# A change to a kernel

A Trainium2 kernel in Tile. Each change is traced through the code before it is run; then its result is given, and at the end why.

## The inputs

From the reference program:

~~~python
kernel_name = 'mk_adj_resnorm_d2_adj_512_ad221b'
def setup_inputs(seed: int = 0):
    np.random.seed(seed)
    _w = jnp.asarray
    def _rec_inputs():
        import jax
        import jax.numpy as jnp
        _gk = jax.random.key(seed)
        x = -0.0003929 + 0.9999 * jax.random.normal(jax.random.fold_in(_gk, 1), (64, 256, 512), jnp.float32)
        _w = (1.0 + jnp.arange(256, dtype=jnp.float32)) ** -0.5
        _w = _w / _w.mean()
        _pij = jnp.clip(0.125 * _w[:, None] * _w[None, :], 0.0, 1.0)
        _a = jax.random.uniform(jax.random.fold_in(_gk, 2), (64, 256, 256)) < _pij
        _a = jnp.logical_or(_a, jnp.swapaxes(_a, -1, -2))
        _a = jnp.logical_or(_a, jnp.eye(256, dtype=bool))
        _af = _a.astype(jnp.float32)
        _af = _af * jax.random.uniform(jax.random.fold_in(_gk, 3), (64, 256, 256), jnp.float32, 0.05, 1)
        adj = _af
        _nm = jnp.ones((64, 256), dtype=bool)
        nodemask = jnp.where(_nm, 1.0, 0.0).astype(jnp.float32)
        return x, adj, nodemask
    x, adj, nodemask = _rec_inputs()
    def _L0_gnn_setup():
        import jax, jax.numpy as jnp
        import numpy as np
        B, N, F_IN, F_HID, F_OUT = (32, 1024, 512, 512, 512)
        def _gcn_layer(x, adj, W, b):
            support = jnp.einsum('bnf,fh->bnh', x, W)
            return jnp.einsum('bnm,bmh->bnh', adj, support) + b
        key = jax.random.key(seed)
        ks = jax.random.split(key, 8)
        def xavier(k, fan_in, fan_out):
            bound = float(np.sqrt(6.0 / (fan_in + fan_out)))
            return jax.random.uniform(k, (fan_in, fan_out), jnp.float32, -bound, bound)
        return {'batch_graph': jax.random.normal(ks[0], (B, N, F_IN), jnp.float32), 'adj': jax.random.uniform(ks[1], (B, N, N), jnp.float32), 'W1': xavier(ks[2], F_IN, F_HID), 'b1': jnp.zeros((F_HID,), jnp.float32), 'W2': xavier(ks[3], F_HID, F_HID), 'b2': jnp.zeros((F_HID,), jnp.float32), 'W3': xavier(ks[4], F_HID, F_OUT), 'b3': jnp.zeros((F_OUT,), jnp.float32)}
    _L0_gnn_all = _L0_gnn_setup()
    _L0_gnn_in = {k: v for k, v in _L0_gnn_all.items() if k in ('W1', 'b1', 'W2', 'b2', 'W3', 'b3', )}
    del _L0_gnn_all
    def _L1_gnn_setup():
        import jax, jax.numpy as jnp
        import numpy as np
        B, N, IN_DIM, ATT_DIM = (2, 8192, 512, 512)
        key = jax.random.key(seed)
        k1, k2, k3, k4 = jax.random.split(key, 4)
        X = jax.random.normal(k1, (B, N, IN_DIM), dtype=jnp.float32)
        adj = jax.random.uniform(k2, (B, N, N), dtype=jnp.float32)
        mask = jnp.ones((B, N), dtype=jnp.float32)
        Wqk = jax.random.normal(k3, (IN_DIM, 2 * ATT_DIM), dtype=jnp.float32) / np.sqrt(IN_DIM)
        Wv = jax.random.normal(k4, (IN_DIM, IN_DIM), dtype=jnp.float32) / np.sqrt(IN_DIM)
        return {'X': X, 'adj': adj, 'mask': mask, 'Wqk': Wqk, 'Wv': Wv}
    _L1_gnn_all = _L1_gnn_setup()
    _L1_gnn_in = {k: v for k, v in _L1_gnn_all.items() if k in ('Wqk', 'Wv', )}
    del _L1_gnn_all
    return {
        "x": x,
        "adj": adj,
        "nodemask": nodemask,
        "L0_gnn_W1": _L0_gnn_in["W1"],
        "L0_gnn_b1": _L0_gnn_in["b1"],
        "L0_gnn_W2": _L0_gnn_in["W2"],
        "L0_gnn_b2": _L0_gnn_in["b2"],
        "L0_gnn_W3": _L0_gnn_in["W3"],
        "L0_gnn_b3": _L0_gnn_in["b3"],
        "L1_gnn_Wqk": _L1_gnn_in["Wqk"],
        "L1_gnn_Wv": _L1_gnn_in["Wv"],
    }
~~~

## The kernel

This version passes the check below.

~~~python
import math
from contextlib import ExitStack
import concourse.bass as bass
import concourse.tile as tile
from concourse import mybir
from concourse.masks import make_identity
from concourse._compat import with_exitstack
FP = mybir.dt.float32
AF = mybir.ActivationFunctionType
OP = mybir.AluOpType
AX = mybir.AxisListType
P = 128
PAIR = 2
G = PAIR
@with_exitstack
def gcn_then_graph_attention(ctx: ExitStack, tc: tile.TileContext, xT, xN, adjT, mask, W1, b1, W2, b2, W3, b3,
                             WqT, WkT, Wv, out):
    nc = tc.nc
    NPAIR = xT.shape[0]
    N, D = 256, 512
    NH, DC = N // P, D // P
    HD = D // 2
    EPS = 1e-5
    ISCALE = 1.0 / math.sqrt(D)
    KEYS = ("T1", "T2", "T3", "T4")
    const = ctx.enter_context(tc.tile_pool(name="const", bufs=1))
    pool = ctx.enter_context(tc.tile_pool(name="work", bufs=1))
    small = ctx.enter_context(tc.tile_pool(name="small", bufs=4))
    psum = ctx.enter_context(tc.tile_pool(name="psum", bufs=8, space=bass.MemoryType.PSUM))
    def bank(shape=(P, G, N)):
        return psum.tile(list(shape), FP, name="ps", tag="ps")
    def tmp():
        return pool.tile([P, D], FP, name="tmp", bufs=6)
    def add(o, a, b):
        nc.vector.tensor_tensor(o, a, b, op=OP.add)
    def padd(o, a, b, op=OP.add):
        nc.gpsimd.tensor_tensor(o, a, b, op=op)
    def load_xT(i):
        t = pool.tile([P, DC, G, N], FP, name="xT", bufs=1)
        nc.sync.dma_start(t, xT[i].rearrange("p (c g n) -> p c g n", c=DC, g=G))
        return [t[:, :2], t[:, 2:]]
    def load_adj(i):
        t = pool.tile([P, NH, G, N], FP, name="aT", bufs=2)
        nc.sync.dma_start(t, adjT[i].rearrange("p (k g n) -> p k g n", k=NH, g=G))
        return t
    def load_x(i):
        t = pool.tile([P, G, NH, D], FP, name="x", tag="x", bufs=1)
        nc.sync.dma_start(t, xN[i].rearrange("p (g h f) -> p g h f", g=G, h=NH))
        return t
    def b_sums(B, Ts, eng):
        sub = OP.subtract
        eng.tensor_tensor(Ts[0], B[1], B[0], op=sub)
        eng.tensor_tensor(Ts[1], B[3], Ts[0], op=sub)
        eng.tensor_tensor(Ts[2], B[3], B[1], op=sub)
        eng.tensor_tensor(Ts[3], B[2], Ts[1], op=sub)
    def halves(t, w):
        return t[:, :w], t[:, w:]
    def shaped(shape):
        t = tmp()
        return t.rearrange("p (a b) -> p a b", a=shape[1]) if len(shape) == 3 else t
    def seven(mm, shape, c11, c12, c21, c22, plus=None):
        x = bank(shape)
        mm(1, x, True)
        t1 = shaped(shape)
        nc.scalar.copy(t1, x)
        if plus is not None:
            padd(t1, t1, plus[0])
        yield
        v = bank(shape)
        mm(7, v, True)
        yield
        mm(6, x, False)
        u = shaped(shape)
        nc.scalar.copy(u, x)
        yield
        y = bank(shape)
        mm(2, y, True)
        c11(y, t1)
        yield
        mm(5, x, False)
        q = shaped(shape)
        nc.scalar.copy(q, x)
        if plus is not None:
            padd(q, q, plus[2])
            padd(u, u, plus[1])
        c22(v, q)
        yield
        mm(3, x, False)
        c12(x)
        yield
        mm(4, v, False)
        c21(v, u)
        yield
    def load_w(w, n):
        q = []
        for k in range(2):
            for j in range(2):
                if (k, j) == (0, 1):
                    t = tmp().rearrange("p (c f) -> p c f", c=2)
                else:
                    t = const.tile([P, 2, HD], FP, name=f"w{n}_{k}{j}")
                q.append(t)
                nc.sync.dma_start(t, w[k * HD:(k + 1) * HD, j * HD:(j + 1) * HD].rearrange("(c p) f -> p c f", p=P))
        ts = [const.tile([P, 2, HD], FP, name=f"w{n}_{s}") for s in KEYS]
        b_sums(q, ts, nc.vector)
        return {1: q[0], 2: q[2], 3: q[3], 4: ts[3], 5: ts[0], 6: ts[1], 7: ts[2]}
    xTs = load_xT(0)
    wl = [load_w(W1, 1)]
    aT0 = load_adj(0)
    bcol = []
    for n, b in ((1, b1), (2, b2)):
        t = const.tile([P, DC], FP, name=f"b{n}")
        nc.sync.dma_start(t, b)
        bcol.append(t)
    wl.append(load_w(W2, 2))
    wl.append(load_w(W3, 3))
    b3b = const.tile([P, D], FP, name="b3b")
    nc.sync.dma_start(b3b, b3.partition_broadcast(P))
    mask_t = const.tile([P, NH, NPAIR * G], FP, name="mask_t")
    nc.sync.dma_start(mask_t, mask.rearrange("p (h b) -> p h b", h=NH))
    mask_s = const.tile([P, NH, NPAIR * G], FP, name="mask_s")
    nc.vector.tensor_scalar(mask_s, mask_t, ISCALE, None, op0=OP.mult)
    ident = const.tile([P, P], FP, name="ident")
    make_identity(nc, ident)
    eps = const.tile([P, 1], FP, name="eps")
    nc.vector.memset(eps, EPS)
    mv = {}
    def make_m():
        qk = []
        for name, w in (("q", WqT), ("k", WkT)):
            qk.append([])
            for d in range(DC):
                if name == "k":
                    t = pool.tile([P, D], FP, name="wkT", tag="sup", bufs=7)
                elif d % 2 == 0:
                    two = pool.tile([P, 2, D], FP, name="wqT", tag="act", bufs=4)
                    t = two[:, 0]
                else:
                    t = two[:, 1]
                nc.sync.dma_start(t, w[d * P:(d + 1) * P, :])
                qk[-1].append(t)
        m = [pool.tile([P, 2, D], FP, name="m0", tag="v", bufs=2), const.tile([P, 2, D], FP, name="m1")]
        v0 = const.tile([P, 2, D], FP, name="v0")
        nc.sync.dma_start(v0, Wv[:HD].rearrange("(c p) f -> p c f", p=P))
        v1 = const.tile([P, 2, D], FP, name="v1")
        nc.sync.dma_start(v1, Wv[HD:].rearrange("(c p) f -> p c f", p=P))
        yield
        for f in range(DC):
            pt = bank((P, D))
            for d in range(DC):
                for j in range(DC):
                    nc.tensor.matmul(pt[:, j * P:(j + 1) * P], lhsT=qk[0][d][:, f * P:(f + 1) * P],
                                     rhs=qk[1][d][:, j * P:(j + 1) * P], start=(d == 0 and j == 0),
                                     stop=(d == DC - 1), skip_group_check=True)
            nc.scalar.copy(m[f // 2][:, f % 2, :], pt)
            yield
        ts = [const.tile([P, 2, D], FP, name=f"mv_{s}") for s in KEYS]
        b_sums((v0, m[0], v1, m[1]), ts, nc.gpsimd)
        mv.update({1: v0, 2: v1, 3: m[1], 4: ts[3], 5: ts[0], 6: ts[1], 7: ts[2]})
        yield
    def a_sums(blk, shape):
        S = [pool.tile(list(shape), FP, name="S", tag="S", bufs=6) for _ in range(4)]
        sub = OP.subtract
        padd(S[2], blk(0, 0), blk(1, 0), sub)
        padd(S[0], blk(1, 0), blk(1, 1))
        padd(S[1], S[0], blk(0, 0), sub)
        padd(S[3], blk(0, 1), S[1], sub)
        return {1: blk(0, 0), 2: blk(0, 1), 4: blk(1, 1), 5: S[0], 6: S[1], 7: S[2], 3: S[3]}
    def support(hT, w):
        src = a_sums(lambda h, k: hT[k][:, :, :, h * P:(h + 1) * P], (P, 2, G, P))
        C = [[pool.tile([P, G, HD], FP, name="sup", tag="sup", bufs=7) for _ in range(2)] for _ in range(2)]
        def mm(n, ps, first):
            for g in range(G):
                for c in range(2):
                    nc.tensor.matmul(ps[:, g], lhsT=src[n][:, c, g], rhs=w[n][:, c], start=(first and g == 0 and c == 0),
                                     stop=(g == G - 1 and c == 1), skip_group_check=True)
        yield from seven(mm, (P, G, HD), lambda y, t: add(C[0][0], y, t), lambda x: nc.scalar.copy(C[0][1], x),
                         lambda v, t: add(C[1][0], v, t), lambda v, t: add(C[1][1], v, t))
        return C
    def aggregate(C, aT, b):
        hT = [pool.tile([P, 2, G, N], FP, name="hT", tag="act", bufs=4) for _ in range(2)]
        for c in range(DC):
            ps = bank()
            for g in range(G):
                for k in range(NH):
                    nc.tensor.matmul(ps[:, g], lhsT=C[k][c // 2][:, g, (c % 2) * P:(c % 2 + 1) * P],
                                     rhs=aT[:, k, g], start=(g == 0 and k == 0), stop=(g == G - 1 and k == NH - 1),
                                     skip_group_check=True)
            nc.scalar.activation(hT[c // 2][:, c % 2], ps, AF.Relu, bias=b[:, c:c + 1])
            yield
        return hT
    def adj_sums(aT):
        S = pool.tile([P, 4, G, P], FP, name="aS", bufs=1)
        blk = lambda i, k: aT[:, k, :, i * P:(i + 1) * P]
        sub = OP.subtract
        padd(S[:, 0], blk(1, 0), blk(1, 1))
        padd(S[:, 1], S[:, 0], blk(0, 0), sub)
        padd(S[:, 2], blk(0, 0), blk(1, 0), sub)
        padd(S[:, 3], blk(0, 1), S[:, 1], sub)
        return {1: blk(0, 0), 2: blk(0, 1), 4: blk(1, 1), 5: S[:, 0], 6: S[:, 1], 7: S[:, 2], 3: S[:, 3]}
    def adj_times(aS, B, c11, c12, c21, c22, plus=None):
        Ts = [pool.tile([P, G, HD], FP, name="T", tag="T", bufs=4) for _ in range(4)]
        b_sums((B[0][0], B[0][1], B[1][0], B[1][1]), Ts, nc.gpsimd)
        mov = {1: B[0][0], 2: B[1][0], 3: B[1][1], 4: Ts[3], 5: Ts[0], 6: Ts[1], 7: Ts[2]}
        def mm(n, ps, first):
            for g in range(G):
                nc.tensor.matmul(ps[:, g], lhsT=aS[n][:, g], rhs=mov[n][:, g], start=(first and g == 0),
                                 stop=(g == G - 1), skip_group_check=True)
        yield from seven(mm, (P, G, HD), c11, c12, c21, c22, plus=plus)
    def stats(src):
        st = small.tile([P, NH, 6], FP, name="st")
        mvt = small.tile([P, NH, 2], FP, name="mv")
        for h in range(NH):
            nc.vector.bn_stats(st[:, h, :], src[:, h, :])
            nc.vector.bn_aggr(mvt[:, h, :], st[:, h, :])
        sd = small.tile([P, NH], FP, name="sd")
        nc.scalar.activation(sd, mvt[:, :, 1], AF.Sqrt, bias=eps)
        rs = small.tile([P, NH], FP, name="rs")
        nc.vector.reciprocal(rs, sd)
        return mvt, rs
    def layernorm(t):
        mvt, rs = stats(t)
        for h in range(NH):
            nc.vector.tensor_scalar(t[:, h, :], t[:, h, :], mvt[:, h, 0:1], rs[:, h:h + 1],
                                    op0=OP.subtract, op1=OP.mult)
    def softmax_rows(w):
        pw = bank((G, N))
        for h in range(NH):
            nc.tensor.transpose(pw[:, h * P:(h + 1) * P], w[:, h, :], ident)
        nmax = small.tile([G, 1], FP, name="nmax")
        nc.vector.tensor_reduce(nmax, pw, AX.X, OP.max, negate=True)
        e = small.tile([G, N], FP, name="e", bufs=1)
        tot = small.tile([G, 1], FP, name="tot")
        nc.scalar.activation(e, pw, AF.Exp, bias=nmax, accum_out=tot)
        rtot = small.tile([G, 1], FP, name="rtot")
        nc.vector.reciprocal(rtot, tot)
        sm = small.tile([G, N], FP, name="smx", bufs=1)
        nc.vector.tensor_scalar(sm, e, rtot, None, op0=OP.mult)
        return sm
    def softmax_cols(sm):
        ps = bank((P, NH, G))
        for h in range(NH):
            nc.tensor.transpose(ps[:, h, :], sm[:, h * P:(h + 1) * P], ident[:G, :G])
        s = small.tile([P, NH, G], FP, name="s", bufs=2)
        nc.vector.tensor_copy(s, ps)
        return s
    def front(i, hT, aT):
        C = yield from support(hT, wl[0])
        nxt = load_xT(i + 1) if i + 1 < NPAIR else None
        hT = yield from aggregate(C, aT, bcol[0])
        C = yield from support(hT, wl[1])
        hT = yield from aggregate(C, aT, bcol[1])
        return hT, nxt
    def back(i, hT, aT, prev):
        x = load_x(i)
        if prev is not None:
            sm = softmax_rows(prev[2])
        src = support(hT, wl[2])
        for _ in range(3):
            next(src)
            yield
        for g in range(G):
            for h in range(NH):
                padd(x[:, g, h, :], x[:, g, h, :], b3b)
        if prev is not None:
            s = softmax_cols(sm)
            for g in range(G):
                finish(i - 1, g, prev, s)
        C = yield from src
        aS = adj_sums(aT)
        r = pool.tile([P, G, NH, D], FP, name="r", bufs=1)
        xb = lambda h, j: x[:, :, h, j * HD:(j + 1) * HD]
        rb = lambda h, j: r[:, :, h, j * HD:(j + 1) * HD]
        yield from adj_times(aS, C, lambda y, t: add(rb(0, 0), y, t), lambda x: add(rb(0, 1), x, xb(0, 1)),
                             lambda v, t: add(rb(1, 0), v, t), lambda v, t: add(rb(1, 1), v, t),
                             plus=(xb(0, 0), xb(1, 0), xb(1, 1)))
        tr = pool.tile([P, 4, NH, 2, 32, 2, G], FP, name="tr", bufs=1)
        x1T = pool.tile([P, NH, 2, P, 2, G], FP, name="x1T", bufs=1)
        for g in range(G):
            layernorm(r[:, g])
            for h in range(NH):
                for k in range(2):
                    nc.vector.transpose(tr[:, :, h, k, :, :, g].rearrange("p q j c -> p c q j"),
                                        r[:, g, h, k * HD:(k + 1) * HD].rearrange("p (c q j) -> p c q j", c=2, q=4))
        for q in range(4):
            for a in range(4):
                nc.sync.dma_start(x1T[q * 32:(q + 1) * 32, :, :, a * 32:(a + 1) * 32].rearrange("p h k j c g -> p (h k) (j c g)"),
                                  tr[a * 32:(a + 1) * 32, q].rearrange("p h k j c g -> p (h k) (j c g)"))
        yield 8
        xm = pool.tile([P, G, NH, D], FP, name="xm", tag="x", bufs=1)
        for h in range(NH):
            for g in range(G):
                b = i * G + g
                nc.scalar.activation(xm[:, g, h, :], r[:, g, h, :], AF.Copy, scale=mask_t[:, h, b:b + 1])
        xmb = [[xm[:, :, h, j * HD:(j + 1) * HD] for j in range(2)] for h in range(2)]
        src = a_sums(lambda h, k: x1T[:, h, k], (P, P, 2, G))
        gt = pool.tile([P, NH, G, D], FP, name="gt", bufs=1)
        gb = lambda h, j: gt[:, h, :, j * HD:(j + 1) * HD]
        w = small.tile([P, NH, G], FP, name="w", bufs=2)
        vs = [None] * G
        def attention(g):
            b = i * G + g
            v = pool.tile([P, NH, D], FP, name="v", tag="v", bufs=2)
            def mm(n, ps, first):
                for c in range(2):
                    nc.tensor.matmul(ps, lhsT=src[n][:, :, c, g], rhs=mv[n][:, c], start=(first and c == 0),
                                     stop=(c == 1), skip_group_check=True)
            def score(y, h):
                prod = tmp()
                nc.vector.scalar_tensor_tensor(prod, y, mask_s[:, h, b:b + 1], gt[:, h, g, :], op0=OP.mult,
                                               op1=OP.mult, accum_out=w[:, h, g:g + 1])
            def c22(ps, t):
                y = tmp()
                add(y, ps, t)
                score(y, 1)
            vs[g] = v
            yield from seven(mm, (P, D), lambda y, t: add(v[:, 0, :], y, t), lambda x: score(x, 0),
                             lambda ps, t: add(v[:, 1, :], ps, t), c22)
        yield from adj_times(aS, xmb, lambda y, t: add(gb(0, 0), y, t), lambda x: nc.scalar.copy(gb(0, 1), x),
                             lambda v, t: add(gb(1, 0), v, t), lambda v, t: add(gb(1, 1), v, t))
        for g in range(G):
            yield from attention(g)
        return r, vs, w
    def finish(i, g, prev, s):
        r, vs, _ = prev
        for h in range(NH):
            nc.vector.scalar_tensor_tensor(vs[g][:, h, :], vs[g][:, h, :], s[:, h, g:g + 1], r[:, g, h, :],
                                           op0=OP.mult, op1=OP.add)
        layernorm(vs[g])
        nc.sync.dma_start(out[i, :, g * NH * D:(g + 1) * NH * D].rearrange("p (h f) -> p h f", h=NH), vs[g])
    def run(*gens):
        res = [None] * len(gens)
        live = {k: 0 for k in range(len(gens))}
        while live:
            k = min(live, key=live.get)
            try:
                hold = next(gens[k])
                live[k] += 1 + (hold or 0)
            except StopIteration as e:
                res[k] = e.value
                del live[k]
        return res
    aTs = aT0
    state = prev = None
    for i in range(NPAIR + 1):
        gens = []
        if i < NPAIR:
            aT = aT0 if i == 0 else load_adj(i)
            gens.append(front(i, xTs, aT))
        if i == 0:
            gens.append(make_m())
        else:
            gens.append(back(i - 1, state[0], state[1], prev))
        res = run(*gens)
        if i > 0:
            prev = res[-1]
        if i < NPAIR:
            hT, xTs = res[0]
            state = (hT, aT)
    sm = softmax_rows(prev[2])
    s = softmax_cols(sm)
    for g in range(G):
        finish(NPAIR - 1, g, prev, s)
def kernel(**inputs):
    import numpy as np
    import concourse.bacc as bacc
    from concourse.bass_utils import run_bass_kernel_spmd
    a = {k: np.asarray(v) for k, v in inputs.items()}
    B, N, D = a["x"].shape
    NP = B // PAIR
    x6 = a["x"].reshape(NP, PAIR, 2, P, D)
    aj = a["adj"].reshape(NP, PAIR, N, 2, P)
    D2 = a["L1_gnn_Wqk"].shape[1] // 2
    col = lambda b: b.reshape(D // P, P).T
    feeds = {
        "xT": a["x"].reshape(NP, PAIR, N, D // P, P).transpose(0, 4, 3, 1, 2).reshape(NP, P, -1),
        "xN": x6.transpose(0, 3, 1, 2, 4).reshape(NP, P, -1),
        "adjT": aj.transpose(0, 4, 3, 1, 2).reshape(NP, P, -1),
        "mask": a["nodemask"].reshape(B, 2, P).transpose(2, 1, 0).reshape(P, -1),
        "W1": a["L0_gnn_W1"], "b1": col(a["L0_gnn_b1"]), "W2": a["L0_gnn_W2"], "b2": col(a["L0_gnn_b2"]),
        "W3": a["L0_gnn_W3"], "b3": a["L0_gnn_b3"],
        "WqT": a["L1_gnn_Wqk"][:, :D2].T, "WkT": a["L1_gnn_Wqk"][:, D2:].T, "Wv": a["L1_gnn_Wv"],
    }
    nc = bacc.Bacc("TRN2", target_bir_lowering=False, num_devices=1)
    arrays, args = {}, []
    for name, v in feeds.items():
        v = np.ascontiguousarray(v)
        arrays[f"in_{name}"] = v
        args.append(nc.dram_tensor(f"in_{name}", v.shape, mybir.dt.from_np(v.dtype), kind="ExternalInput").ap())
    args.append(nc.dram_tensor("out_0", (NP, P, PAIR * 2 * D), FP, kind="ExternalOutput").ap())
    with tile.TileContext(nc) as tc:
        gcn_then_graph_attention(tc, *args)
    r = run_bass_kernel_spmd(nc, [arrays], core_ids=[0])
    o = r.results[0]["out_0"].reshape(NP, P, PAIR, 2, D)
    return np.ascontiguousarray(o.transpose(0, 2, 3, 1, 4).reshape(B, N, D))
~~~

## The check

Each version is built for the chip and then run in the instruction-level simulator with its race detector on. The run must end, and the outputs must be finite and agree with the reference within bounds. A version can fail by a data race, a semaphore race, a deadlock, NaN or inf, wrong values, a read of memory that it has not written, or a refusal by the build. The simulator fills memory that was never written with NaN and refuses most reads of bytes that still belong to an earlier tile. Tile gives a tile its slot at its first write; tiles of one tag take their slots in the order in which the code first writes them, while other ready work may be reordered; a deadlock over slots is found when the kernel is built.

## Change 1, to the kernel above

~~~diff
--- before.py
+++ after.py
@@ -25,8 +25,11 @@
     KEYS = ("T1", "T2", "T3", "T4")
     const = ctx.enter_context(tc.tile_pool(name="const", bufs=1))
     pool = ctx.enter_context(tc.tile_pool(name="work", bufs=1))
-    small = ctx.enter_context(tc.tile_pool(name="small", bufs=4))
+    small = ctx.enter_context(tc.tile_pool(name="small", bufs=2))
+    dram = ctx.enter_context(tc.tile_pool(name="dram", bufs=2, space=bass.MemoryType.DRAM))
     psum = ctx.enter_context(tc.tile_pool(name="psum", bufs=8, space=bass.MemoryType.PSUM))
+    E = mybir.EngineType
+    ctx.enter_context(tc.manual_schedule(engines={E.PE, E.DVE, E.Activation, E.Pool, E.SP}))
     def bank(shape=(P, G, N)):
         return psum.tile(list(shape), FP, name="ps", tag="ps")
     def tmp():
@@ -49,12 +52,10 @@
         return t
     def b_sums(B, Ts, eng):
         sub = OP.subtract
+        eng.tensor_tensor(Ts[2], B[3], B[1], op=sub)
         eng.tensor_tensor(Ts[0], B[1], B[0], op=sub)
         eng.tensor_tensor(Ts[1], B[3], Ts[0], op=sub)
-        eng.tensor_tensor(Ts[2], B[3], B[1], op=sub)
         eng.tensor_tensor(Ts[3], B[2], Ts[1], op=sub)
-    def halves(t, w):
-        return t[:, :w], t[:, w:]
     def shaped(shape):
         t = tmp()
         return t.rearrange("p (a b) -> p a b", a=shape[1]) if len(shape) == 3 else t
@@ -93,9 +94,9 @@
         yield
     def load_w(w, n):
         q = []
-        for k in range(2):
+        for k in (1, 0):
             for j in range(2):
-                if (k, j) == (0, 1):
+                if (k, j) == (1, 1):
                     t = tmp().rearrange("p (c f) -> p c f", c=2)
                 else:
                     t = const.tile([P, 2, HD], FP, name=f"w{n}_{k}{j}")
@@ -126,19 +127,12 @@
     nc.vector.memset(eps, EPS)
     mv = {}
     def make_m():
-        qk = []
-        for name, w in (("q", WqT), ("k", WkT)):
-            qk.append([])
-            for d in range(DC):
-                if name == "k":
-                    t = pool.tile([P, D], FP, name="wkT", tag="sup", bufs=7)
-                elif d % 2 == 0:
-                    two = pool.tile([P, 2, D], FP, name="wqT", tag="act", bufs=4)
-                    t = two[:, 0]
-                else:
-                    t = two[:, 1]
+        wq = pool.tile([P, DC, D], FP, name="wqT", tag="r", bufs=1)
+        qk = [[wq[:, d] for d in range(DC)],
+              [pool.tile([P, D], FP, name="wkT", tag="T", bufs=4) for _ in range(DC)]]
+        for d in range(DC):
+            for t, w in ((qk[0][d], WqT), (qk[1][d], WkT)):
                 nc.sync.dma_start(t, w[d * P:(d + 1) * P, :])
-                qk[-1].append(t)
         m = [pool.tile([P, 2, D], FP, name="m0", tag="v", bufs=2), const.tile([P, 2, D], FP, name="m1")]
         v0 = const.tile([P, 2, D], FP, name="v0")
         nc.sync.dma_start(v0, Wv[:HD].rearrange("(c p) f -> p c f", p=P))
@@ -158,16 +152,19 @@
         b_sums((v0, m[0], v1, m[1]), ts, nc.gpsimd)
         mv.update({1: v0, 2: v1, 3: m[1], 4: ts[3], 5: ts[0], 6: ts[1], 7: ts[2]})
         yield
-    def a_sums(blk, shape):
-        S = [pool.tile(list(shape), FP, name="S", tag="S", bufs=6) for _ in range(4)]
+    def a_sums(blk, part=None):
+        S = [pool.tile([P, 2, G, P], FP, name="S", tag="S", bufs=11) for _ in range(4)]
         sub = OP.subtract
-        padd(S[2], blk(0, 0), blk(1, 0), sub)
-        padd(S[0], blk(1, 0), blk(1, 1))
-        padd(S[1], S[0], blk(0, 0), sub)
-        padd(S[3], blk(0, 1), S[1], sub)
-        return {1: blk(0, 0), 2: blk(0, 1), 4: blk(1, 1), 5: S[0], 6: S[1], 7: S[2], 3: S[3]}
-    def support(hT, w):
-        src = a_sums(lambda h, k: hT[k][:, :, :, h * P:(h + 1) * P], (P, 2, G, P))
+        def first():
+            padd(S[2], blk(0, 0), blk(1, 0), sub)
+        def rest(n=3):
+            padd(S[0], blk(1, 0), blk(1, 1))
+            padd(S[1], S[0], blk(0, 0), sub)
+            padd(S[3], blk(0, 1), S[1], sub)
+        return {1: blk(0, 0), 2: blk(0, 1), 4: blk(1, 1), 5: S[0], 6: S[1], 7: S[2], 3: S[3]}, first, rest
+    def lower_first(hT):
+        return lambda h, k: hT[1 - k][:, :, :, h * P:(h + 1) * P]
+    def support(src, w):
         C = [[pool.tile([P, G, HD], FP, name="sup", tag="sup", bufs=7) for _ in range(2)] for _ in range(2)]
         def mm(n, ps, first):
             for g in range(G):
@@ -179,7 +176,8 @@
         return C
     def aggregate(C, aT, b):
         hT = [pool.tile([P, 2, G, N], FP, name="hT", tag="act", bufs=4) for _ in range(2)]
-        for c in range(DC):
+        src, first, rest = a_sums(lower_first(hT))
+        for c in (2, 3, 0, 1):
             ps = bank()
             for g in range(G):
                 for k in range(NH):
@@ -187,8 +185,12 @@
                                      rhs=aT[:, k, g], start=(g == 0 and k == 0), stop=(g == G - 1 and k == NH - 1),
                                      skip_group_check=True)
             nc.scalar.activation(hT[c // 2][:, c % 2], ps, AF.Relu, bias=b[:, c:c + 1])
+            if c == 3:
+                first()
+            if c == 1:
+                rest()
             yield
-        return hT
+        return src
     def adj_sums(aT):
         S = pool.tile([P, 4, G, P], FP, name="aS", bufs=1)
         blk = lambda i, k: aT[:, k, :, i * P:(i + 1) * P]
@@ -198,31 +200,25 @@
         padd(S[:, 2], blk(0, 0), blk(1, 0), sub)
         padd(S[:, 3], blk(0, 1), S[:, 1], sub)
         return {1: blk(0, 0), 2: blk(0, 1), 4: blk(1, 1), 5: S[:, 0], 6: S[:, 1], 7: S[:, 2], 3: S[:, 3]}
-    def adj_times(aS, B, c11, c12, c21, c22, plus=None):
+    def t_sums(B):
         Ts = [pool.tile([P, G, HD], FP, name="T", tag="T", bufs=4) for _ in range(4)]
         b_sums((B[0][0], B[0][1], B[1][0], B[1][1]), Ts, nc.gpsimd)
+        return Ts
+    def adj_times(aS, B, Ts, c11, c12, c21, c22, plus=None):
         mov = {1: B[0][0], 2: B[1][0], 3: B[1][1], 4: Ts[3], 5: Ts[0], 6: Ts[1], 7: Ts[2]}
         def mm(n, ps, first):
             for g in range(G):
                 nc.tensor.matmul(ps[:, g], lhsT=aS[n][:, g], rhs=mov[n][:, g], start=(first and g == 0),
                                  stop=(g == G - 1), skip_group_check=True)
         yield from seven(mm, (P, G, HD), c11, c12, c21, c22, plus=plus)
-    def stats(src):
-        st = small.tile([P, NH, 6], FP, name="st")
-        mvt = small.tile([P, NH, 2], FP, name="mv")
-        for h in range(NH):
-            nc.vector.bn_stats(st[:, h, :], src[:, h, :])
-            nc.vector.bn_aggr(mvt[:, h, :], st[:, h, :])
-        sd = small.tile([P, NH], FP, name="sd")
-        nc.scalar.activation(sd, mvt[:, :, 1], AF.Sqrt, bias=eps)
-        rs = small.tile([P, NH], FP, name="rs")
-        nc.vector.reciprocal(rs, sd)
-        return mvt, rs
-    def layernorm(t):
-        mvt, rs = stats(t)
-        for h in range(NH):
-            nc.vector.tensor_scalar(t[:, h, :], t[:, h, :], mvt[:, h, 0:1], rs[:, h:h + 1],
-                                    op0=OP.subtract, op1=OP.mult)
+    def row_stats(st, src):
+        nc.vector.bn_stats(st, src)
+    def inv_std(mvt):
+        rs = small.tile([P, NH, G], FP, name="rs")
+        nc.vector.tensor_scalar(rs, mvt[:, :, :, 1], EPS, -0.5, op0=OP.add, op1=OP.pow)
+        nb = small.tile([P, NH, G], FP, name="nb")
+        nc.vector.scalar_tensor_tensor(nb, mvt[:, :, :, 0], -1.0, rs, op0=OP.mult, op1=OP.mult)
+        return rs, nb
     def softmax_rows(w):
         pw = bank((G, N))
         for h in range(NH):
@@ -234,9 +230,8 @@
         nc.scalar.activation(e, pw, AF.Exp, bias=nmax, accum_out=tot)
         rtot = small.tile([G, 1], FP, name="rtot")
         nc.vector.reciprocal(rtot, tot)
-        sm = small.tile([G, N], FP, name="smx", bufs=1)
-        nc.vector.tensor_scalar(sm, e, rtot, None, op0=OP.mult)
-        return sm
+        nc.vector.tensor_scalar(e, e, rtot, None, op0=OP.mult)
+        return e
     def softmax_cols(sm):
         ps = bank((P, NH, G))
         for h in range(NH):
@@ -244,57 +239,75 @@
         s = small.tile([P, NH, G], FP, name="s", bufs=2)
         nc.vector.tensor_copy(s, ps)
         return s
-    def front(i, hT, aT):
-        C = yield from support(hT, wl[0])
+    def front(i, hT, src, aT):
+        C = yield from support(src, wl[0])
         nxt = load_xT(i + 1) if i + 1 < NPAIR else None
-        hT = yield from aggregate(C, aT, bcol[0])
-        C = yield from support(hT, wl[1])
-        hT = yield from aggregate(C, aT, bcol[1])
-        return hT, nxt
-    def back(i, hT, aT, prev):
+        src = yield from aggregate(C, aT, bcol[0])
+        C = yield from support(src, wl[1])
+        src = yield from aggregate(C, aT, bcol[1])
         x = load_x(i)
-        if prev is not None:
-            sm = softmax_rows(prev[2])
-        src = support(hT, wl[2])
-        for _ in range(3):
-            next(src)
-            yield
-        for g in range(G):
+        steps = support(src, wl[2])
+        next(steps)
+        yield
+        next(steps)
+        yield
+        aS = adj_sums(aT)
+        next(steps)
+        yield
+        for g in range(G):
+            next(steps)
             for h in range(NH):
                 padd(x[:, g, h, :], x[:, g, h, :], b3b)
-        if prev is not None:
-            s = softmax_cols(sm)
-            for g in range(G):
-                finish(i - 1, g, prev, s)
-        C = yield from src
-        aS = adj_sums(aT)
+            yield
+        nS = None
+        if nxt is not None:
+            nS, first, rest = a_sums(lower_first(nxt))
+            first()
+            rest()
+        C = yield from steps
+        return C, aS, x, nxt, nS
+    def back(i, C, aS, x, aT_next):
+        Ts = t_sums(C)
         r = pool.tile([P, G, NH, D], FP, name="r", bufs=1)
         xb = lambda h, j: x[:, :, h, j * HD:(j + 1) * HD]
         rb = lambda h, j: r[:, :, h, j * HD:(j + 1) * HD]
-        yield from adj_times(aS, C, lambda y, t: add(rb(0, 0), y, t), lambda x: add(rb(0, 1), x, xb(0, 1)),
-                             lambda v, t: add(rb(1, 0), v, t), lambda v, t: add(rb(1, 1), v, t),
+        st = small.tile([P, NH, G, 6], FP, name="st")
+        mvt = small.tile([P, NH, G, 2], FP, name="mvt")
+        def block(o, a, b, h=None):
+            add(o, a, b)
+            if h is not None:
+                for g in range(G):
+                    nc.vector.bn_stats(st[:, h, g], r[:, g, h, :])
+                for g in range(G):
+                    nc.vector.bn_aggr(mvt[:, h, g], st[:, h, g])
+        yield from adj_times(aS, C, Ts, lambda y, t: add(rb(0, 0), y, t), lambda x: block(rb(0, 1), x, xb(0, 1), 0),
+                             lambda v, t: block(rb(1, 0), v, t, 1), lambda v, t: add(rb(1, 1), v, t),
                              plus=(xb(0, 0), xb(1, 0), xb(1, 1)))
-        tr = pool.tile([P, 4, NH, 2, 32, 2, G], FP, name="tr", bufs=1)
-        x1T = pool.tile([P, NH, 2, P, 2, G], FP, name="x1T", bufs=1)
-        for g in range(G):
-            layernorm(r[:, g])
-            for h in range(NH):
-                for k in range(2):
-                    nc.vector.transpose(tr[:, :, h, k, :, :, g].rearrange("p q j c -> p c q j"),
-                                        r[:, g, h, k * HD:(k + 1) * HD].rearrange("p (c q j) -> p c q j", c=2, q=4))
-        for q in range(4):
-            for a in range(4):
-                nc.sync.dma_start(x1T[q * 32:(q + 1) * 32, :, :, a * 32:(a + 1) * 32].rearrange("p h k j c g -> p (h k) (j c g)"),
-                                  tr[a * 32:(a + 1) * 32, q].rearrange("p h k j c g -> p (h k) (j c g)"))
-        yield 8
+        rs, nb = inv_std(mvt)
+        b = i * G
+        mrs = small.tile([P, NH, G], FP, name="mrs")
+        nc.vector.tensor_tensor(mrs, rs, mask_t[:, :, b:b + G], op=OP.mult)
+        mnb = small.tile([P, NH, G], FP, name="mnb")
+        nc.vector.tensor_tensor(mnb, nb, mask_t[:, :, b:b + G], op=OP.mult)
         xm = pool.tile([P, G, NH, D], FP, name="xm", tag="x", bufs=1)
+        tr = pool.tile([P, 4, 32, NH, 2, 2, G], FP, name="tr", tag="gt", bufs=1)
+        x1T = pool.tile([P, P, NH, 2, 2, G], FP, name="x1T", bufs=1)
         for h in range(NH):
             for g in range(G):
-                b = i * G + g
-                nc.scalar.activation(xm[:, g, h, :], r[:, g, h, :], AF.Copy, scale=mask_t[:, h, b:b + 1])
+                nc.scalar.activation(xm[:, g, h, :], r[:, g, h, :], AF.Identity, scale=mrs[:, h, g:g + 1],
+                                     bias=mnb[:, h, g:g + 1])
+                nc.vector.tensor_scalar(r[:, g, h, :], r[:, g, h, :], rs[:, h, g:g + 1], nb[:, h, g:g + 1],
+                                        op0=OP.mult, op1=OP.add)
+                for k in range(2):
+                    nc.vector.transpose(tr[:, :, :, h, k, :, g].rearrange("p q j c -> p c q j"),
+                                        r[:, g, h, k * HD:(k + 1) * HD].rearrange("p (c q j) -> p c q j", c=2, q=4))
+        via = dram.tile([4, P, D], FP, name="via")
+        nc.sync.dma_start(via.rearrange("q p e -> p q e"), tr.rearrange("p q j h k c g -> p q (j h k c g)"))
+        for q in range(4):
+            nc.sync.dma_start(x1T[q * 32:(q + 1) * 32].rearrange("p (a j) h k c g -> p a (j h k c g)", a=4),
+                              via[q].rearrange("(a i) e -> i a e", a=4))
         xmb = [[xm[:, :, h, j * HD:(j + 1) * HD] for j in range(2)] for h in range(2)]
-        src = a_sums(lambda h, k: x1T[:, h, k], (P, P, 2, G))
-        gt = pool.tile([P, NH, G, D], FP, name="gt", bufs=1)
+        gt = pool.tile([P, NH, G, D], FP, name="gt", tag="gt", bufs=1)
         gb = lambda h, j: gt[:, h, :, j * HD:(j + 1) * HD]
         w = small.tile([P, NH, G], FP, name="w", bufs=2)
         vs = [None] * G
@@ -303,64 +316,89 @@
             v = pool.tile([P, NH, D], FP, name="v", tag="v", bufs=2)
             def mm(n, ps, first):
                 for c in range(2):
-                    nc.tensor.matmul(ps, lhsT=src[n][:, :, c, g], rhs=mv[n][:, c], start=(first and c == 0),
+                    nc.tensor.matmul(ps, lhsT=src[n][:, c, g], rhs=mv[n][:, c], start=(first and c == 0),
                                      stop=(c == 1), skip_group_check=True)
             def score(y, h):
-                prod = tmp()
-                nc.vector.scalar_tensor_tensor(prod, y, mask_s[:, h, b:b + 1], gt[:, h, g, :], op0=OP.mult,
+                nc.vector.scalar_tensor_tensor(y, y, mask_s[:, h, b:b + 1], gt[:, h, g, :], op0=OP.mult,
                                                op1=OP.mult, accum_out=w[:, h, g:g + 1])
             def c22(ps, t):
-                y = tmp()
-                add(y, ps, t)
-                score(y, 1)
+                add(t, ps, t)
+                score(t, 1)
             vs[g] = v
             yield from seven(mm, (P, D), lambda y, t: add(v[:, 0, :], y, t), lambda x: score(x, 0),
                              lambda ps, t: add(v[:, 1, :], ps, t), c22)
-        yield from adj_times(aS, xmb, lambda y, t: add(gb(0, 0), y, t), lambda x: nc.scalar.copy(gb(0, 1), x),
+        yield from adj_times(aS, xmb, t_sums(xmb), lambda y, t: add(gb(0, 0), y, t), lambda x: nc.scalar.copy(gb(0, 1), x),
                              lambda v, t: add(gb(1, 0), v, t), lambda v, t: add(gb(1, 1), v, t))
+        src, first, rest = a_sums(lambda h, k: x1T[:, :, h, k].rearrange("p n c g -> p c g n"))
+        first()
+        rest()
         for g in range(G):
             yield from attention(g)
         return r, vs, w
-    def finish(i, g, prev, s):
-        r, vs, _ = prev
-        for h in range(NH):
-            nc.vector.scalar_tensor_tensor(vs[g][:, h, :], vs[g][:, h, :], s[:, h, g:g + 1], r[:, g, h, :],
-                                           op0=OP.mult, op1=OP.add)
-        layernorm(vs[g])
-        nc.sync.dma_start(out[i, :, g * NH * D:(g + 1) * NH * D].rearrange("p (h f) -> p h f", h=NH), vs[g])
-    def run(*gens):
-        res = [None] * len(gens)
-        live = {k: 0 for k in range(len(gens))}
-        while live:
-            k = min(live, key=live.get)
-            try:
-                hold = next(gens[k])
-                live[k] += 1 + (hold or 0)
-            except StopIteration as e:
-                res[k] = e.value
-                del live[k]
+    def finish(i, prev):
+        r, vs, w = prev
+        sm = softmax_rows(w)
+        yield
+        s = softmax_cols(sm)
+        for g in range(G):
+            for h in range(NH):
+                nc.vector.scalar_tensor_tensor(vs[g][:, h, :], vs[g][:, h, :], s[:, h, g:g + 1], r[:, g, h, :],
+                                               op0=OP.mult, op1=OP.add)
+        yield
+        st = small.tile([P, NH, G, 6], FP, name="st")
+        mvt = small.tile([P, NH, G, 2], FP, name="mvt")
+        for g in range(G):
+            for h in range(NH):
+                nc.vector.bn_stats(st[:, h, g], vs[g][:, h, :])
+                yield
+        for g in range(G):
+            for h in range(NH):
+                nc.vector.bn_aggr(mvt[:, h, g], st[:, h, g])
+        rs, nb = inv_std(mvt)
+        yield
+        for g in range(G):
+            for h in range(NH):
+                nc.scalar.activation(vs[g][:, h, :], vs[g][:, h, :], AF.Identity, scale=rs[:, h, g:g + 1],
+                                     bias=nb[:, h, g:g + 1])
+                yield
+            nc.sync.dma_start(out[i, :, g * NH * D:(g + 1) * NH * D].rearrange("p (h f) -> p h f", h=NH), vs[g])
+    ORDER = ("F E F" + " B F" + " B F E" + " B F E" * 5 + " F E" * 3 + " B F E" + " B F E" * 3 + " B F" * 3 +
+             (" B F" * 2 + " B" + " B F" * 3 + " B") * 2)
+    def run(order, **gens):
+        res = {}
+        for k in order + "".join(k for k in "FBE") * 60:
+            if k in gens and k not in res:
+                try:
+                    next(gens[k])
+                except StopIteration as e:
+                    res[k] = e.value
+        assert len(res) == len(gens)
         return res
-    aTs = aT0
     state = prev = None
+    xS, first, rest = a_sums(lower_first(xTs))
+    first()
+    rest()
+    aT_next = aT0
     for i in range(NPAIR + 1):
-        gens = []
+        gens = {}
         if i < NPAIR:
-            aT = aT0 if i == 0 else load_adj(i)
-            gens.append(front(i, xTs, aT))
+            aT = aT_next
+            aT_next = load_adj(i + 1) if i + 1 < NPAIR else None
+            gens["F"] = front(i, xTs, xS, aT)
         if i == 0:
-            gens.append(make_m())
+            gens["B"] = make_m()
         else:
-            gens.append(back(i - 1, state[0], state[1], prev))
-        res = run(*gens)
+            gens["B"] = back(i - 1, *state, None)
+        if prev is not None:
+            gens["E"] = finish(i - 2, prev)
+        res = run(ORDER.replace(" ", "") if i else "FB" * 6, **gens)
         if i > 0:
-            prev = res[-1]
+            prev = res["B"]
         if i < NPAIR:
-            hT, xTs = res[0]
-            state = (hT, aT)
-    sm = softmax_rows(prev[2])
-    s = softmax_cols(sm)
-    for g in range(G):
-        finish(NPAIR - 1, g, prev, s)
+            C, aS, x, xTs, xS = res["F"]
+            state = (C, aS, x)
+    for _ in finish(NPAIR - 1, prev):
+        pass
 def kernel(**inputs):
     import numpy as np
     import concourse.bacc as bacc
~~~

### Trace

1. The hunks in order.
 - Pools: `small` goes to `bufs=2`, a DRAM pool `dram` is added, and `tc.manual_schedule` is set over PE, DVE, Activation, Pool and SP.
 - `b_sums` writes `Ts[2]` first.
 - `load_w` reads row block 1 first, and the `tmp()` holds block (1,1).
 - `make_m`: `wqT` moves to tag "r", `wkT` to tag "T".
 - `a_sums`: tag "S" goes to 11 slots and is split into `first`/`rest`. `lower_first` swaps the k halves.
 - `aggregate`: column order 2,3,0,1, and the sums are made inside it.
 - `t_sums` is split out of `adj_times`. `row_stats` and `inv_std` replace `stats`. `softmax_rows` works in place.
 - `front` takes over the third support, `adj_sums`, `load_x` and the next `nS`.
 - `back`: statistics by block, `tr` in tag "gt", the shuffle goes through `via` in DRAM, and scores are written in place.
 - `finish` becomes a generator. `ORDER` fixes the interleave, and `load_adj(i + 1)` moves to the head of iteration i.

2. Swapped halves. `lower_first` gives blk(h,0)=hT[1] and blk(h,1)=hT[0]. `load_w` gives q=[w10,w11,w00,w01]. Product 1 is upper rows × hT[1] × w10 and product 2 is hT[0] × w00, whose sum is the full contraction. `q[1]` (w11) is used only in `b_sums`, so a `tmp()` is enough. In `aggregate`, c=2,3 write hT[1] before `first()` reads blk(0,0) and blk(1,0). `rest()` follows c=1. This closes.

3. Step numbers, from the yields. `seven` yields 7 times.
 - F1-F7 support 1; F8 `load_xT` and c=2; F9-F11 the other columns; F12-F18 support 2; F19-F22 aggregate; F23 `load_x`; F25 `adj_sums`; F28 `nS`; F29 product 4.
 - B1-B7 first `adj_times`; B8 normalise, `tr`, `via`, `xm`, then product 1 of the second `adj_times`; B9 product 7, B10 product 6, B11 product 2 with c11, B12 product 5 with c22, B13 product 3, B14 product 4; B15-B28 attention.
 - E1-E12 `finish`.
 - `ORDER` gives F1 E1 F2 B1 F3 B2 F4 E2 B3 ... F12 E10 B8 F13 E11 B9 ... B14 F19 B15 F20 ... B19 F23 ... B26 F28 B27 F29 B28.

4. Tag "x", one slot. x(i-1) is last read at B6, `xm` is first written at B8 and last read at B13, and `load_x(i)` comes at F23, after B19. This closes. Tag "r": the old r is read at E2, and the new one is first written at B4, after E2. This closes.

5. Tags "S", "sup", "T", "act". At F22 the live S tiles are 4 of `x1T` and 4 of hT, 8 of 11. At F28 one of each is still live, plus 4 new ones, so 6. For "sup", four carried tiles and F4-F6 make 7; F7 takes the slot of C[0][0] or C[0][1], whose last reads are in B1. For "T", Ts[3] is read at B7 and rewritten at B8. "act" holds two pairs. These close.

6. SBUF space in bytes per partition.
 - const: weights 3×7×2048=43008; b3b 2048; masks 1024; ident 512; m1, v0, v1 12288; mv sums 16384; b1, b2, eps 96. Sum 75360.
 - work: tmp 12288, xT 8192, aT 8192, x 8192, act 16384, sup 14336, S 22528, aS 4096, T 8192, r 8192, x1T 8192, gt 8192, v 8192. Sum 135168.
 - small: st 192, ten padded tags at 64 (mvt, rs, nb, mrs, mnb, nmax, tot, rtot, s, w) 640, e 1024. Sum 1856.
 - Total 212384. The Trainium skill's SBUF page leaves about 208 KiB, 212992. It fits by a few hundred bytes.

7. The rings in `small`. `st` of `finish` lives E3-E7 and that of `back` B6-B7, so two slots suffice. The same holds for `mvt` and `rs`. `bn_stats` for h=0 runs at B6, after both halves of row block 0 (B4, B6). For h=1 it runs at B7, after c22 (B5) and c21 (B7). This closes.

8. Operand legality. `score` writes fp32 back into PSUM from DVE, which is allowed, with one PSUM input. `padd` touches only SBUF. The DMAs touch SBUF and DRAM only.

9. Tag "aT", `bufs=2`, unchanged in `load_adj`. When is a slot free for `load_adj(i + 1)`? Iteration 0: aT0 and `load_adj(1)` fill both slots. Iteration 1 begins with `load_adj(2)`, which needs aT0 released. `adj_sums` returns `{1: blk(0, 0), 2: blk(0, 1), 4: blk(1, 1), ...}`, views of aT0 and not copies. `back(0)` runs in iteration 1 and uses them as `lhsT=aS[n][:, g]`. The last such read is product 4 of the second `adj_times`, B14. So the load on `nc.sync` must wait for B14's matmul.

10. Is that only a late prefetch? SP is in the `manual_schedule` set, so its instructions keep code order, and a DMA's semaphore wait is held on the issuing sequencer (the Trainium skill's DMA page). Behind `load_adj(2)` on SP stands `nc.sync.dma_start(via.rearrange("q p e -> p q e"), tr...)` of B8. It cannot issue before B14's matmul.

11. Does B14 need that DMA? `tr` has `tag="gt", bufs=1`, and `gt` has the same tag and the same single slot. The first write of `gt` is `add(gb(0, 0), y, t)` on DVE at B11. It needs `tr` released, and the reader of `tr` is the `via` DMA. DVE is in code order too, so `lambda v, t: add(gb(1, 1), v, t)` at B12 comes after B11. That add reads bank `v`, and B14 is `mm(4, v, False)`, which accumulates into the same bank and must follow the read.

12. The cycle closes: `load_adj(2)` → B14 matmul → B12 add → B11 write of `gt` → release of `tr` → `via` DMA → behind `load_adj(2)` on SP. Could an earlier aT slot be spare? aT(1) is in use by `front(1)`, so no. Could SP run the shuffle first? Only if SP were left free to reorder, and the set names `E.SP`. In the old code `load_adj(i)` came when aT(i-2) was already finished with, and `tr` and `gt` had separate slots.

13. Remaining places. `load_xT` at F8 follows product 4 at F7. The `x1T` reads in `a_sums` come at B15, after the DMAs in code. The out DMAs precede the next `v` write at B18. In iteration 0 `make_m` has no such pair. Nothing there comes before the cycle.

14. Weighing. The algebra, the rings and the space close. The prefetch of the adjacency moved one iteration early with two slots, while its views live to B14; together with the shared "gt" slot and the ordered SP queue, this gives a cycle in iteration 1 on every schedule that keeps the written order. The forecast is a deadlock over slots, found at build. The remaining doubt is how strictly `manual_schedule` orders SP, since its body is not printed.

Verdict before the run: it deadlocks (chance of passing: 12 in 100).

### Result

The version deadlocked.

~~~text
DeadlockException: Deadlock detected!
Tile aT_473 (needed by I-474, InstDMACopy from kernel.py::47) is waiting for a slot of tag 'aT' (without tag= or offset=, a tile's tag is its name) of pool 'work' (bufs=2); all of that tag's slots are held by aT_148, aT_89.
Tile gt_649 (needed by I-691, InstTensorTensor from kernel.py::38) is waiting for a slot of tag 'gt' (without tag= or offset=, a tile's tag is its name) of pool 'work' (bufs=1); all of that tag's slots are held by tr_625.
If the tiles on a line above must be live at the same time, raise bufs= for their tag or give some of them another tag.
  line 429, in kernel: with tile.TileContext(nc) as tc:
~~~

## Trying a fix

Steps 9 to 12 found it: aT_473 is the early `load_adj(i + 1)`, held up by aT_89 and aT_148. gt_649 waits for tr_625, whose `via` DMA stands behind that load. The load must follow B14 in SP's order; a third 4096-byte slot exceeds step 6's few hundred spare bytes.

~~~diff
--- before.py
+++ after.py
@@ -384,5 +384,4 @@
         if i < NPAIR:
             aT = aT_next
-            aT_next = load_adj(i + 1) if i + 1 < NPAIR else None
             gens["F"] = front(i, xTs, xS, aT)
         if i == 0:
@@ -393,4 +392,5 @@
             gens["E"] = finish(i - 2, prev)
         res = run(ORDER.replace(" ", "") if i else "FB" * 6, **gens)
+        aT_next = load_adj(i + 1) if i + 1 < NPAIR else None
         if i > 0:
             prev = res["B"]
~~~

After `run`, the matmul of B14 precedes the load in code, so the older adjacency slot can be released without anything behind the load. On SP the load now directly follows `load_x` of F23 and still precedes the next iteration's F8. No slot or byte is added. Counting the other tags in code order finds every release before its reuse. The remaining risk is a fault the deadlock hid: the DRAM round trip or the in-place PSUM scores. Chance of passing: 82 in 100.

The patched version was refused by the build.

~~~text
DOES NOT COMPILE: (TensorScalarPtr: I-615)Source Kernel "kernel:"File "kernel.py",line 218 [INTERNAL_ERROR] [NCC_IXCG864] ISA check failed
 6# 0x000055A81286059B in bin/walrus_driver
[cut]
~~~

### A second try, on top of the first

The deadlock is gone, and a refusal it hid now shows. The message, which is cut, names TensorScalarPtr I-615 at line 218 and says `ISA check failed`, without naming a field. Counting from the hunk at new line 200, line 218 is `nc.vector.tensor_scalar(rs, mvt[:, :, :, 1], EPS, -0.5, op0=OP.add, op1=OP.pow)` in `inv_std`. It is the only use of `OP.pow`; the passing kernel took `AF.Sqrt` with `bias=eps`, then `nc.vector.reciprocal`. The power operation is therefore the likely field. A repair has to give rs the inverse root of variance plus EPS without it. Doing so inside `inv_std` serves both `back` and `finish`, and keeps the folded scale and bias. Writing the root into rs and inverting in place needs no new tag.

~~~diff
--- before.py
+++ after.py
@@ -216,5 +216,6 @@
     def inv_std(mvt):
         rs = small.tile([P, NH, G], FP, name="rs")
-        nc.vector.tensor_scalar(rs, mvt[:, :, :, 1], EPS, -0.5, op0=OP.add, op1=OP.pow)
+        nc.scalar.activation(rs, mvt[:, :, :, 1], AF.Sqrt, bias=eps)
+        nc.vector.reciprocal(rs, rs)
         nb = small.tile([P, NH, G], FP, name="nb")
         nc.vector.scalar_tensor_tensor(nb, mvt[:, :, :, 0], -1.0, rs, op0=OP.mult, op1=OP.mult)
~~~

The refused instruction is gone, and both replacements appear in the passing kernel. `eps` is still allocated and set, and rs is elementwise overwritten, so the few hundred spare bytes stay. The Activation instruction follows the `bn_aggr` calls in code, so it adds no backward wait. The risk is a second refusal behind the first, such as the `nb` line with its immediate -1.0 or the PSUM score output, or a race over `via`. The rest closed when counted. Chance of passing: 80 in 100.

The patched version passed the check.

The run confirms that both faults are gone: the load after `run` closes no cycle, and `AF.Sqrt` with `reciprocal` builds and keeps the values. This cures both in the check; the patched version was not run on a chip. The first try's "The load must follow B14 in SP's order" is stricter than the rule: it is enough that nothing behind the load on SP is needed to reach B14's matmul, so a place right after the `via` and `x1T` copies of B8 would also break this cycle. That `OP.pow` was the refused field remains an inference, since the whole instruction was replaced. The load gives up its place ahead of the iteration, and the root moves back to the Scalar engine.

## Why change 1 failed

The deciding rule is that a load needing a slot must not stand, on an ordered queue, ahead of work which that slot's release needs. It follows from the slot waits and from `E.SP` in `manual_schedule`. Before the change no manual order was set, the load for iteration i reused the slot of iteration i - 2, whose readers had all come earlier in the code, and `tr` and `gt` had separate slots.

The second fault has its own rule: an instruction must pass the build's ISA check after scheduling has succeeded, so a deadlock can hide a refused form. The kernel before the change kept clear of it with a Scalar square root and a Vector reciprocal.

On a chip. The build stops while the instructions are being ordered, so no program exists and nothing reaches a chip.

The trace in hindsight. Steps 9 to 12 decided the deadlock and hold. The result also bears out the order on SP that step 14 left in doubt because the body of `manual_schedule` is not printed. Recounting gives 212384 bytes against about 208 KiB, as in step 6, and the patched version adds none, since the root is written into `rs`. The step numbers of B, F and E also recount.

Step 8 did not examine `op1=OP.pow`. The first try ran that line unchanged and the build refused it; with the line replaced, the patched version passed.

To carry over. When a prefetch moves earlier under a fixed queue order, find the last read of the tile whose slot it needs, views included, and check that nothing behind the prefetch on its queue is needed to reach that read. A tag newly shared by two tiles, as `tr` and `gt` here, can close such a cycle. Check each newly introduced instruction form as well, because a deadlock found first can hide its refusal.
